# A change to a kernel

A Trainium2 kernel in raw Bass. Each change is traced through the code before it is run; then its result is given, and at the end why.

## The inputs

The reference program's inputs, by name, type and shape:

~~~text
x: float32 [32, 56, 128]
ctx_1024: float32 [32, 1500, 128]
L0_attn_w_qkv: float32 [384, 128]
L0_attn_w_proj: float32 [128, 128]
L0_attn_b_proj: float32 [128]
L0_xattn_wq: float32 [128, 128]
L0_xattn_wk: float32 [128, 128]
L0_xattn_wv: float32 [128, 128]
L0_xattn_w_proj: float32 [128, 128]
L0_xattn_b_proj: float32 [128]
L0_ffn_bn_gamma: float32 [128]
L0_ffn_bn_beta: float32 [128]
L0_ffn_w_q: float32 [2048, 128]
L0_ffn_keys_p: float32 [8, 32, 2, 128]
L0_ffn_down: float32 [8192, 128]
L0_ffn_up: float32 [8192, 128]
~~~

## The kernel

This version passes the check below. Parts that the changes do not touch are left out, as marked.

~~~python
import concourse.bass as bass
from concourse import mybir
from contextlib import ExitStack
F32 = mybir.dt.float32
F16 = mybir.dt.float16
U16 = mybir.dt.uint16
U32 = mybir.dt.uint32
ALU = mybir.AluOpType
ACT = mybir.ActivationFunctionType
AX = mybir.AxisListType
B, T, C = 32, 56, 128
CTX = 1500
HEADS, HD = 16, 8
NH, NK, TOPK = 8, 32, 8
TP = 64
PAIRS = B // 2
AHEAD = 3
LOOPED = PAIRS - 2 * AHEAD
TOK = B * T
VW = 2 * HD + 2
ROWS = 125
NT = CTX // ROWS
BANK = 512
TG = 4
NG = NT // TG
RING = 4
TURNS_AHEAD = 3
TILE = 128
DUOS = TOK // (2 * TILE)
EXPERTS = NK * NK
U, V = 128, 8
HK = NH * TOPK
NCAND = 20
SPANS = ((0, 1, 8, 0), (1, 1, 4, 8), (2, 2, 2, 12), (4, 4, 1, 16))
MARKED = ((0, 4, 0), (4, 12, 8), (12, 16, 4), (16, 20, 16))
FULL, LATE = 12, TOPK // 2
LN_EPS = 1e-5
BN_EPS = 1e-5
W_UP = 16384.0
PACK_A = [("wq", C), ("wqs", C), ("wk", C), ("wks", C), ("ident", C), ("wv", C), ("cos", 2 * TP), ("sin", 2 * TP),
          ("slot", 4), ("bias1", C), ("wproj", C), ("xwq", C), ("xwk", C), ("xwv", C), ("xproj", C),
          ("bias2", C), ("gamma", 1), ("beta", 1)]
ROW_GROUPS = ((0, 2), (2, 8), (8, PAIRS))
PACK_B = [("keys", 2 * NH * NK), ("down", EXPERTS), ("up", EXPERTS)]
def columns(pack):
    at, out = 0, {}
    for name, n in pack:
        out[name] = (at, at + n)
        at += n
    return out, at
class Chain:
    def __init__(self, eng, sem):
        self.eng, self.sem, self.base, self.n = eng, sem, 0, 0
    def did(self, ins):
        ins.then_inc(self.sem, 1)
        self.n += 1
        return ins
    def wait(self, but=0):
        self.eng.wait_ge(self.sem, self.base + self.n - but)
    def wait_apart(self, stand, but=0):
        self.wait(but)
        self.eng.sem_inc(stand, 1)
    def enter(self, i, per_pass):
        self.start, self.per_pass = self.n, per_pass
        self.base = i * per_pass
    def leave(self, passes):
        assert self.n - self.start == self.per_pass, (self.n - self.start, self.per_pass)
        self.n, self.base = self.start + self.per_pass * passes, 0
def decoder_block(nc, x, zeros, ctx, ctx_t, pack_a, pack_b, pack_q, out):
# ... lines 70 to 72 left out
    with ExitStack() as stack:
        def sb(name, shape, dt=F32):
            return stack.enter_context(nc.sbuf_tensor(name, shape, dt))
        def sem(name):
            return stack.enter_context(nc.semaphore(name))
        KA = sb("KA", [128, na])
        KB = sb("KB", [128, nb])
        def wa(name):
            return KA[:, ca[name][0]:ca[name][1]]
        def wb(name):
            return KB[:, cb[name][0]:cb[name][1]]
        ident = wa("ident")
        XA = sb("XA", [128, 4 * PAIRS * C])
        def xpart(n):
            return XA[:, n * PAIRS * C:(n + 1) * PAIRS * C].rearrange("p (a c) -> p a c", c=C)
# ... lines 88 to 94 left out
        XT = sb("XT", [128, 2 * TOK])
# ... lines 96 to 104 left out
        CTXF = 2 * NT * C
        ARENA = RING * CTXF + 6 * CTX + NT * 128 + 256
        AR = sb("AR", [128, ARENA])
        used = [0]
        def take(n):
            at = used[0]
            used[0] += n
            assert used[0] <= ARENA, (used[0], ARENA)
            return AR[:, at:at + n]
# ... lines 114 to 136 left out
        gelu = take(V * TOK).rearrange("p (v n) -> p v n", v=V)
        pick_u = take(U * TILE // 2).bitcast(F16).rearrange("p (n u) -> p n u", u=U)
# ... lines 139 to 154 left out
        cand = sb("cand", [128, 2, NH, NCAND])
        cexp = sb("cexp", [128, NCAND, 2, NH])
        best = sb("best", [128, 2, NH, TOPK])
        pos = sb("pos", [128, 2, NH, TOPK], U16)
        hit = xn_[:, :, :].rearrange("p a c -> p (a c)")[:, 0:NCAND * HK].bitcast(F16).rearrange("p (c t k) -> p c t k", c=NCAND, t=2)
        ident16 = sb("ident16", [128, 128], F16)
        weight = sb("weight", [128, 2, HK])
        eT = sb("eT", [128, TILE, 2], U16)
        eu = sb("eu", [128, TILE, 2], U16)
        eu8 = sb("eu8", [128, TILE, V], U16)
        ev = sb("ev", [128, TILE], U16)
        halves = sb("halves", [128, TILE, 2], F16)
        w_lo, w_hi = halves[:, :, 0], halves[:, :, 1]
        both = halves[:, :, :].rearrange("p n w -> p (n w)").bitcast(F32)
        pick_v = sb("pick_v", [128, V, TILE], F16)
        placed = sb("placed", [128, 2 * V, TILE], F32)
        parts16 = placed[:, :, :].rearrange("p v n -> p (v n)").bitcast(F16).rearrange("p (v n w) -> p v n w", v=2 * V, w=2)
        b_lo, b_hi = parts16[:, :, :, 0], parts16[:, :, :, 1]
        act_w = x2[:, :, :].rearrange("p a c -> p (a c)").rearrange("p (t v n) -> p t v n", t=2, v=V)
        iota_v = sb("iota_v", [128, V, TILE], U16)
        iota_u = sb("iota_u", [128, V], U16)
        iota_c = sb("iota_c", [128, NCAND, HK], U16)
        res = sb("res", [128, 2, C])
        PS = stack.enter_context(nc.psum_tensor("PS", [128, 8, BANK], F32))
        ground = x2[:, 0:4, :].rearrange("p a c -> p (a c)")
        X_BANKS = (5, 5, 4, 4)
        Q_BANKS = (0, 4, 4, 4)
        HALF = PAIRS // 2
        P_BANKS = (5, 6, 3)
        O_BANK = 7
        def y_bank(p):
            return O_BANK if isinstance(p, int) and p == PAIRS - 1 else 4
        TURNS = ((1, 0, 0), (1, 1, 1), (1, 2, 2), (0, 0, 4), (0, 1, 5), (0, 2, 6), (1, 3, 3), (0, 3, 0))
        def bank(n, a=0, b=BANK):
            return PS[:, n, a:b]
# ... lines 190 to 202 left out
        def _(sp):
            sp.sem_inc(s["out_done"], 16)
            rows_out = out.rearrange("b t c -> (b t) c")
            for b in range(2):
                sp.dma_start(x0[b * TP + T:(b + 1) * TP, :, :], zeros).then_inc(s["pads_in"], 16)
            rows_in = x.rearrange("(a b) t c -> b t a c", b=2)
            def load_rows(n):
                half = slice(*ROW_GROUPS[n])
                for b in range(2):
                    sp.dma_start(x0[b * TP:b * TP + T, half, :], rows_in[b, :, half, :]).then_inc(s[f"x_in{n}"], 16)
            load_rows(0)
            load_rows(1)
            load_rows(2)
            sp.dma_start(KA[:, first_a:na], pack_a[:, first_a:na]).then_inc(s["ka2_in"], 16)
            def load(p):
                sp.dma_start(ring_rows[p % RING], ctx[p]).then_inc(s[f"ctx{p % RING}"], 16)
            def load_turned(p):
                n = p % TURNS_AHEAD
                sp.dma_start(turned_rows[n], ctx_t[p]).then_inc(s[f"cT_in{n}"], 16)
            for p in range(RING):
                load(p)
                if p < TURNS_AHEAD - 1:
                    load_turned(p)
            sp.dma_start(KB[:, :], pack_b).then_inc(s["kb_in"], 16)
            sp.wait_ge(s["bias_added"], PAIRS)
            sp.dma_start(fwq, pack_q).then_inc(s["kb_in"], 16)
            sp.wait_ge(s["x1_done"], PAIRS)
            load_turned(TURNS_AHEAD - 1)
            for p in range(TURNS_AHEAD, PAIRS):
                sp.wait_ge(s["s2_psum"], p - TURNS_AHEAD + 1)
                load_turned(p)
                if p >= RING:
                    sp.wait_ge(s["o2_psum"], p - RING + 1)
                    load(p)
            with sp.Fori(0, DUOS - 1) as i:
                sp.wait_ge(s["res_ready"], i + 2)
                sp.dma_start(rows_out[bass.ds(i * 2 * TILE, 2 * TILE), :].rearrange("(t p) c -> p t c", p=TILE),
                             res[:, :, :]).then_inc(s["out_done"], 16)
            for t in range(2):
                sp.wait_ge(s["res_ready"], DUOS + 1 + t)
                sp.dma_start(rows_out[TOK - (2 - t) * TILE:TOK - (1 - t) * TILE, :], res[:, t, :]).then_inc(s["out_done"], 16)
            sp.wait_ge(s["out_done"], 16 * DUOS + 32)
        @block.gpsimd
        def _(pool):
# ... lines 247 to 254 left out
            for n in range(2):
                ch.did(nc.gpsimd.memset(vx[n][TP:128, :, :, 2 * HD + 1:VW], 1.0))
            ch.wait()
            pool.sem_inc(s["zeros_done"], 1)
            pool.wait_ge(s["ka_in"], 16)
            for name in ("pads_in", "x_in0", "x_in1", "x_in2"):
                pool.wait_ge(s[name], 32)
            def rotate(p, par):
                pool.wait_ge(s["rope_ready"], p + 1)
                pool.sem_inc(s["apart_pool"], 1)
                nc.gpsimd.tensor_tensor(rot_q[par], rope[:, 0:128], rope[:, 256:384], ALU.add).then_inc(s["rot_q_ready"], 1)
                nc.gpsimd.tensor_tensor(x1[:, bass.ds(p, 1), :], x0[:, bass.ds(p, 1), :],
                                        wa("bias1").rearrange("p (o c) -> p o c", o=1), ALU.add).then_inc(s["bias_added"], 1)
            rotate(0, 0)
            rotate(1, 1)
            with pool.Fori(1, PAIRS // 2) as i:
                for j in range(2):
                    rotate(2 * i + j, j)
            pool.wait_ge(s["x1_done"], PAIRS)
            ch.did(nc.gpsimd.memset(placed[:, :, :], 0.0))
            ch.did(nc.gpsimd.iota(iota_v[:, :, :], pattern=[[1, V], [0, TILE]], base=0, channel_multiplier=0))
            ch.did(nc.gpsimd.iota(iota_u[:, :], pattern=[[1, V]], base=0, channel_multiplier=0))
            for c0, c1, first in MARKED:
                ch.did(nc.gpsimd.iota(iota_c[:, c0:c1, :], pattern=[[1, c1 - c0], [0, HK]], base=first, channel_multiplier=0))
            ch.did(nc.gpsimd.tensor_copy(ident16[:, :], ident))
            ch.wait()
            pool.sem_inc(s["iota_done"], 1)
            pool.wait_ge(s["t_copied"], 12)
            nc.gpsimd.memset(hit[:, FULL:NCAND, :, :], 0.0).then_inc(s["iota_done"], 1)
            def numbers(i, t):
                pool.wait_ge(s["index_ready"], 2 * i + (t + 1))
                if t == 0 and not (isinstance(i, int) and i == 0):
                    pool.wait_ge(s["picks"], i)
                pool.sem_inc(s["apart_pool"], 1)
                ch.did(nc.gpsimd.tensor_scalar(idf[:, t, 0], idx[:, t, 0], float(NK), 0.0, ALU.mult, ALU.add))
                ch.did(nc.gpsimd.tensor_copy(idf[:, t, 1], idx[:, t, 1]))
                ch.wait()
                ch.did(nc.gpsimd.tensor_tensor(
                    cexp[:, :, t, :].rearrange("p (a b) h -> p a b h", b=4)[:, 0:4:3],
                    idf[:, t, 0, :, 0:1].rearrange("p h (a o) -> p a o h", o=1).to_broadcast([128, 2, 4, NH]),
                    idf[:, t, 1, :, :].rearrange("p h (a b) -> p a b h", a=2), ALU.add))
                for a0, na_, nb_, at in ((1, 1, 4, 4), (2, 2, 2, 8), (4, 4, 1, 16)):
# ... lines 297 to 300 left out
            def last_numbers():
                numbers(DUOS - 1, 1)
                ch.wait()
                pool.sem_inc(s["last_cexp"], 1)
            def experts(i, t):
                if t == 0:
                    pool.wait_ge(s["cand_ready"], 2 * i + 2)
                ch.wait()
                pool.wait_ge(s["hit_ready"], 2 * i + (t + 1))
                for c0, c1, k0 in ((0, FULL, 0), (FULL, NCAND, LATE)):
                    h4 = hit[:, c0:c1, t, :].rearrange("p c (h k) -> p c h k", h=NH)[:, :, :, k0:TOPK]
                    last = nc.gpsimd.tensor_tensor(h4, h4, cexp[:, c0:c1, t, :].rearrange("p c (h o) -> p c h o", o=1).to_broadcast([128, c1 - c0, NH, TOPK - k0]),
                                                   ALU.mult)
                last.then_inc(s["expert_ready"], 1)
            def mix(i, gated, tiles=2):
                pool.wait_ge(s["mix_copied"], 2 * i + 2)
                pool.wait_ge(s["h_done"], (V // 2) * (i + 1))
                if gated:
                    pool.wait_ge(s["cand_ready"], 2 * i + 5)
                pool.sem_inc(s["apart_pool"], 1)
                for t in range(tiles):
                    nc.gpsimd.tensor_tensor(act_w[:, t], act_w[:, t], gelu[:, :, bass.ds(i * 2 * TILE + t * TILE, TILE)], ALU.mult).then_inc(s["mixed"], 1)
            def round_ahead(i):
                for t in range(2):
                    numbers(i, t)
                    experts(i, t)
            round_ahead(0)
            round_ahead(1)
            def duo(i, ahead=True):
                mix(i - 1, ahead)
                if ahead:
                    round_ahead(i + 1)
# ... lines 333 to 342 left out
        def within(p):
            return not isinstance(p, int) or 0 <= p < PAIRS
        def after(p, n):
            return not isinstance(p, int) or p >= n
        def before(i, n):
            return not isinstance(i, int) or i + n < DUOS
        def at(p, n):
            return isinstance(p, int) and p == n
        def self_attention(eng, step, chain=None, per_pass=0):
            for p in range(-AHEAD, AHEAD):
                step(p, p % 2)
            with eng.Fori(0, LOOPED // 2) as i:
                if chain:
                    chain.enter(i, per_pass)
                for j in range(2):
                    step(2 * i + (AHEAD + j), (AHEAD + j) % 2)
            if chain:
                chain.leave(LOOPED // 2)
            for p in range(AHEAD + LOOPED, PAIRS + 2):
                step(p, p % 2)
        @block.scalar
        def _(act):
            act.dma_start(KA[:, 0:first_a], pack_a[:, 0:first_a]).then_inc(s["ka_in"], 16)
            def table_ahead(n, function):
                nc.scalar.activation(spare[:, n:n + 1], ident[:, 0:1], function)
            def first_deviations(n):
                half = slice(*ROW_GROUPS[n])
                act.wait_ge(s["ln1_var"], n + 1)
                nc.scalar.activation(rstd[:, half], veps[:, half], ACT.Sqrt).then_inc(s["ln1_std"], 1)
            first_deviations(0)
            act.sem_inc(s["res_ready"], 1)
            act.wait_ge(s["zeros_done"], 1)
            def softmax(p, par):
                act.wait_ge(s["s1_read"], p + 1)
                nc.scalar.activation(prob1[par][:, :, 0:T], prob1[par][:, :, 0:T], ACT.Exp, scale=HD ** -0.5).then_inc(s["p1_ready"], 1)
            def att_copy(p):
                act.wait_ge(s["attT_psum"], p + 1)
                nc.scalar.activation(attT, bank(7, 0, 128), ACT.Copy).then_inc(s["attT_ready"], 1)
            def values(p, par):
                act.wait_ge(s["v_psum"], p + 1)
                if after(p, 2):
                    act.wait_ge(s["o1_psum"], p - 1)
                for a in range(2):
                    r = slice(a * TP, (a + 1) * TP)
                    nc.scalar.activation(vx[par][r, :, :, a * HD:(a + 1) * HD], bank(5, 0, 128)[r].rearrange("p (b h d) -> p b h d", b=2, d=HD),
                                         ACT.Copy).then_inc(s["vx_ready"], 1)
            def row_copy(p, par):
                act.wait_ge(s["xcT_psum"], p + 1)
                nc.scalar.activation(xcT[par], bank(6, 256, 384), ACT.Copy).then_inc(s["xcT_ready"], 1)
            def prob_copy(p):
                for g in range(2):
                    act.wait_ge(s["p1T_psum"], 2 * p + (g + 1))
                    nc.scalar.activation(prob1T[:, 4 * g:4 * g + 4, :], bank(3 + g).rearrange("p (h n) -> p h n", h=4), ACT.Copy).then_inc(s["p1T_ready"], 1)
            def step1(p, par):
                if within(p - 1):
# ... lines 398 to 403 left out
                if at(p, PAIRS - 3):
                    act.wait_ge(s["folded"], 2)
                    for n, dst in enumerate((A2, Wvp)):
                        nc.scalar.activation(dst[:, :], bank(5, 256 + n * 128, 384 + n * 128), ACT.Copy).then_inc(s["fold_copied"], 1)
                if at(p, PAIRS - 2):
                    deviations(0, HALF, 1)
# ... lines 410 to 423 left out
            def deviations(p0, p1, n):
                act.wait_ge(s["ln_var"], n)
                nc.scalar.activation(rstd[:, p0:p1], veps[:, p0:p1], ACT.Sqrt).then_inc(s["ln_std"], 1)
            def rows_copy(g):
                act.wait_ge(s["t_psum"], g + 1)
                nc.scalar.activation(xl2T[:, g * BANK:(g + 1) * BANK], bank(X_BANKS[g]), ACT.Copy).then_inc(s["t_copied"], 1)
            def queries_copy(g):
                act.wait_ge(s["q2_psum"], g + 1)
                nc.scalar.activation(q2T[:, g * BANK:(g + 1) * BANK], bank(Q_BANKS[g]), ACT.Copy).then_inc(s["q2_copied"], 1)
            def prob_copies(p):
                for g in (0, 1):
                    act.wait_ge(s["p2T_psum"], NG * p + (g + 1))
                    nc.scalar.activation(prob2T[0:ROWS, g * TG:(g + 1) * TG, :],
                                         bank(P_BANKS[g])[0:ROWS, :].rearrange("p (t n) -> p t n", t=TG),
                                         ACT.Copy).then_inc(s["p2T_a"], 1)
            def exps(p, par):
                act.wait_ge(s["m2_ready"], p + 1)
                nc.scalar.activation(prob2[par].rearrange("p (g m) -> p g m", g=NG), PS[:, 0:NG, 0:TG * ROWS], ACT.Exp,
                                     bias=nb2[:, 0:1], scale=0.25, accum_out=sum2[:, par:par + 1]).then_inc(s["p2_ready"], 1)
            def out_copy(p):
                act.wait_ge(s["o2T_psum"], p + 1)
                nc.scalar.activation(oT, bank(y_bank(p), 128, 256), ACT.Copy).then_inc(s["oT_ready"], 1)
            self_attention(act, step1)
            rows_copy(1)
# ... lines 448 to 452 left out
            def step(p, par):
                out_copy(p - 1)
                prob_copies(p)
                exps(p + 1, 1 - par)
# ... lines 457 to 467 left out
            table_ahead(0, ACT.Sqrt)
            def token_copies(n0, n1):
                for n in range(n0, n1):
                    normal, g, b = TURNS[n]
                    act.wait_ge(s["t_psum"], 4 + n + 1)
                    nc.scalar.activation((xlT if normal else x2T)[:, g * 448:(g + 1) * 448].rearrange("p (a t) -> p a t", t=T),
                                         bank(b).rearrange("p (a t) -> p a t", t=TP)[:, :, 0:T], ACT.Copy).then_inc(s["t_copied"], 1)
            token_copies(0, 2)
            out_copy(15)
# ... lines 477 to 481 left out
            act.wait_ge(s["folded"], 3)
            nc.scalar.activation(Wsim[:, :], bank(7), ACT.Copy).then_inc(s["fold_copied"], 1)
            token_copies(7, 8)
            act.wait_ge(s["bn_ready"], 1)
            def normed(i, t):
                act.wait_ge(s["sim_psum"], 2 * i + (t + 1))
                nc.scalar.activation(xbn[:, t, :], xlT[:, bass.ds(i * 2 * TILE + t * TILE, TILE)], ACT.Identity,
                                     scale=bsc[:, 2:3], bias=bsc[:, 3:4]).then_inc(s["xbn_ready"], 1)
            def weights(i, t):
                act.wait_ge(s["best_ready"], 2 * i + (t + 1))
                if after(i, 1) and t == 0:
                    act.wait_ge(s["ew_psum"], i)
                nc.scalar.activation(weight[:, t, :].rearrange("p (h k) -> p h k", h=NH), best[:, t], ACT.Sigmoid).then_inc(s["weight_ready"], 1)
            def mix_copies(i, b0, b1):
                for b in range(b0, b1):
                    act.wait_ge(s["bank_spread"], 4 * i + (b + 1))
                    last = nc.scalar.activation(act_w[:, :, :, b * 32:(b + 1) * 32].rearrange("p t v n -> p (t v) n"),
                                                bank(b).rearrange("p (n w) -> p w n", w=2 * V), ACT.Copy, scale=1.0 / W_UP)
                last.then_inc(s["mix_copied"], 1)
            def weights_between(i):
                mix_copies(i, 0, 3)
                weights(i + 1, 1)
                mix_copies(i, 3, 4)
            def last_rows():
                act.wait_ge(s["out_done"], 16 * (DUOS - 1) + 16)
                for t in range(2):
                    act.wait_ge(s["out_psum"], DUOS + t)
                    nc.scalar.activation(res[:, t, :], bank(4 + t, 0, 128), ACT.Copy).then_inc(s["res_ready"], 1)
            def rows(i):
                act.wait_ge(s["out_psum"], i + 1)
                act.wait_ge(s["out_done"], 16 * i + 16)
                nc.scalar.activation(res[:, :, :], bank(7, 0, 256).rearrange("p (t c) -> p t c", t=2), ACT.Copy).then_inc(s["res_ready"], 1)
            def residual(i):
                for t in range(2):
                    last = nc.scalar.activation(x2s[:, t, :], x2T[:, bass.ds(i * 2 * TILE + t * TILE, TILE)], ACT.Copy)
                last.then_inc(s["x2s_ready"], 1)
            def gelus(i):
                for r in range(V // 2):
                    act.wait_ge(s["h_psum"], (V // 2) * i + (r + 1))
                    nc.scalar.activation(gelu[:, 2 * r:2 * r + 2, bass.ds(i * 2 * TILE, 2 * TILE)],
                                         bank(r).rearrange("p (v n) -> p v n", v=2), ACT.Gelu).then_inc(s["h_done"], 1)
            def expert_copies(i):
                act.wait_ge(s["ew_psum"], i + 1)
                nc.scalar.activation(eT[:, :, :], bank(6, 0, 128).rearrange("p (n o) -> p n o", o=1).to_broadcast([128, TILE, 2]), ACT.Copy)
                nc.scalar.activation(w_hi, bank(6, 128, 256), ACT.Copy, scale=W_UP).then_inc(s["ew_copied"], 1)
            def first_u(i):
                act.wait_ge(s["eu8_ready"], i + 1)
                nc.scalar.activation(pick_u[:, :, 0:V], eu8[:, :, :], ACT.Relu, scale=-1.0, bias=1.0)
                nc.scalar.activation(pick_u[:, :, U - V:U], eu8[:, :, :], ACT.Relu, bias=last_u[:, 0:1]).then_inc(s["first_u"], 1)
            def duo(i):
                if before(i, 2):
# ... lines 533 to 560 left out
        def _(dve):
            ch = Chain(dve, s["dve"])
            def aggregates(p0, p1):
                ch.wait()
                for p in range(p0, p1):
                    ch.did(nc.vector.bn_aggr(mv[:, p, :], stats[:, p, :]))
            def variances(done, p0=0, p1=PAIRS):
                ch.wait()
                nc.vector.tensor_scalar_add(veps[:, p0:p1], mv[:, p0:p1, 1], LN_EPS).then_inc(s[done], 1)
            def pair_stats(src, p):
                ch.did(nc.vector.bn_stats(stats[:, bass.ds(p, 1), :].rearrange("p o c -> p (o c)"), src[:, bass.ds(p, 1), :].rearrange("p o c -> p (o c)")))
            def inverse(p0, p1):
                ch.did(nc.vector.reciprocal(rstd[:, p0:p1], rstd[:, p0:p1]))
                ch.wait()
            def layer_norm(src, p0, p1):
                for p in range(p0, p1):
                    last = nc.vector.tensor_scalar(xn_[:, p, :], src[:, p, :], mv[:, p, 0:1], rstd[:, p:p + 1], ALU.subtract, ALU.mult)
                    if p % 4 == 3 or p == p1 - 1:
                        last.then_inc(s["ln_done"], 1)
                    else:
                        last.then_inc(s["dve"], 1)
                        ch.n += 1
# ... lines 583 to 586 left out
            def first_norm(n):
                a, z = ROW_GROUPS[n]
                dve.wait_ge(s[f"x_in{n}"], 32)
                for p in range(a, z):
                    ch.did(nc.vector.bn_stats(stats[:, p, :], x0[:, p, :]))
                aggregates(a, z)
                variances("ln1_var", a, z)
            def first_inverse(n):
                dve.wait_ge(s["ln1_std"], n + 1)
                inverse(*ROW_GROUPS[n])
# ... lines 597 to 599 left out
            def normed(p, par):
                nc.vector.tensor_scalar(xc[par], x0[:, bass.ds(p, 1), :].rearrange("p o c -> p (o c)"), mv[:, bass.ds(p, 1), 0],
                                        rstd[:, bass.ds(p, 1)], ALU.subtract, ALU.mult).then_inc(s["xc_ready"], 1)
            def rotate(p, par):
                dve.wait_ge(s["qk_psum"], p + 1)
                if after(p, 1):
                    dve.wait_ge(s["rot_q_ready"], p)
                nc.vector.tensor_tensor(rope.rearrange("p (t r n) -> p t r n", t=2, r=2), bank(0).rearrange("p (t r n) -> p t r n", t=2, r=2),
                                        KA[:, ca["cos"][0]:ca["sin"][1]].rearrange("p (t o n) -> p t o n", t=2, o=1).to_broadcast([128, 2, 2, 128]),
                                        ALU.mult).then_inc(s["rope_ready"], 1)
                dve.wait_ge(s["rope_ready"], p + 1)
                if after(p, 1):
                    dve.wait_ge(s["kx_ready"], p)
                ch.did(nc.vector.tensor_tensor(rot_k, rope[:, 128:256], rope[:, 384:512], ALU.add))
                ch.wait()
                nc.vector.tensor_tensor(kx[par], rot_k.rearrange("p (o n) -> p o n", o=1).to_broadcast([128, 4, 128]),
                                        wa("slot").rearrange("p (g o) -> p g o", o=1).to_broadcast([128, 4, 128]), ALU.mult).then_inc(s["kx_ready"], 1)
            def softmax(p, par):
                dve.wait_ge(s["s1_psum"], p + 1)
                S = PS[:, 1:3, :].rearrange("p b (h k) -> p (b h) k", k=TP)[:, :, 0:T]
                ch.did(nc.vector.tensor_reduce(neg1[:, :], S, AX.X, ALU.max, negate=True))
                ch.wait()
                nc.vector.tensor_tensor(prob1[par][:, :, 0:T], S, neg1[:, :].rearrange("p (h o) -> p h o", o=1).to_broadcast([128, HEADS, T]),
                                        ALU.add).then_inc(s["s1_read"], 1)
            def normalise1(p):
                dve.wait_ge(s["o1_psum"], p + 1)
                o = bank(6, 0, HEADS // 2 * VW).rearrange("p (h d) -> p h d", d=VW)
                ch.did(nc.vector.reciprocal(inv1[:, :].rearrange("p (h a) -> p h a", a=2), o[:, :, 2 * HD:VW]))
                ch.wait()
                nc.vector.tensor_tensor(att.rearrange("p (h a d) -> p h a d", a=2, d=HD), o[:, :, 0:2 * HD].rearrange("p h (a d) -> p h a d", a=2),
                                        inv1[:, :].rearrange("p (h a o) -> p h a o", a=2, o=1).to_broadcast([128, HEADS // 2, 2, HD]),
                                        ALU.mult).then_inc(s["att_ready"], 1)
            def residual1(p):
                dve.wait_ge(s["y1_psum"], p + 1)
                dve.wait_ge(s["bias_added"], p + 1)
                nc.vector.tensor_tensor(x1[:, bass.ds(p, 1), :], bank(7, 128, 256).rearrange("p (o n) -> p o n", o=1),
                                        x1[:, bass.ds(p, 1), :], ALU.add).then_inc(s["x1_done"], 1)
                dve.wait_ge(s["x1_done"], p + 1)
                pair_stats(x1, p)
            def maximum(p):
                dve.wait_ge(s["s2_psum"], p + 1)
                ch.did(nc.vector.tensor_reduce(max2[:, :], PS[:, 0:NG, 0:TG * ROWS], AX.XY, ALU.max))
                ch.wait()
                nc.vector.tensor_scalar_mul(nb2[:, :], max2[:, :], -0.25).then_inc(s["m2_ready"], 1)
# ... lines 644 to 673 left out
            def prob_copy(p, par):
                dve.wait_ge(s["p2_ready"], p + 1)
                nc.vector.reciprocal(inv2[:, par:par + 1], sum2[:, par:par + 1]).then_inc(s["dve"], 1)
                ch.n += 1
                dve.wait_ge(s["p2T_psum"], NG * p + 3)
                nc.vector.tensor_copy(prob2T[0:ROWS, 2 * TG:3 * TG, :],
                                      bank(P_BANKS[2])[0:ROWS, :].rearrange("p (t n) -> p t n", t=TG)).then_inc(s["p2T_d"], 1)
            def residual(p, par):
                dve.wait_ge(s["y2_psum"], p + 1)
                nc.vector.tensor_tensor(x2[:, bass.ds(p, 1), :], bank(y_bank(p), 256, 384).rearrange("p (o n) -> p o n", o=1),
                                        x1[:, bass.ds(p, 1), :], ALU.add).then_inc(s["x2_done"], 1)
                dve.wait_ge(s["x2_done"], p + 2)
                pair_stats(x2, p)
            def normalise(p, par):
                dve.wait_ge(s["o2_psum"], p + 1)
                nc.vector.tensor_scalar(o2, bank(7, 0, 128), inv2[:, par:par + 1], None, ALU.mult).then_inc(s["o2_ready"], 1)
            def second_bias(p0, p1):
                half = x1[:, p0:p1, :]
                dve.wait_ge(s["ln_done"], p1 // 4)
                ch.did(nc.vector.tensor_tensor(half, half, wa("bias2").rearrange("p (o c) -> p o c", o=1).to_broadcast([128, p1 - p0, C]), ALU.add))
                ch.wait()
# ... lines 695 to 705 left out
            def step(p, par):
                normalise(p - 1, 1 - par)
                maximum(p + 1)
                residual(p - 1, 1 - par)
                prob_copy(p, par)
# ... lines 711 to 734 left out
            def token_stats(g):
                dve.wait_ge(s["t_copied"], 4 + TURNS.index((1, g, g)) + 1)
                ch.did(nc.vector.bn_stats(bst[:, g, :], xlT[:, g * 448:(g + 1) * 448]))
# ... lines 738 to 768 left out
                def places(a, h0, h1):
                    for h in range(h0, h1):
                        ch.did(nc.vector.max_index(i_t[:, a, h, :], v_t[:, a, h, :], sim[:, a, h, :]))
# ... lines 772 to 801 left out
            def mark(i, t, but=0):
                ch.wait(but)
                if after(i, 1):
                    dve.wait_ge(s["ew_psum"], i)
                nc.vector.tensor_tensor(
                    hit[:, 0:FULL, t, :], pos[:, t].rearrange("p (o h) k -> p o (h k)", o=1).to_broadcast([128, FULL, HK]),
                    iota_c[:, 0:FULL, :], ALU.is_equal)
                nc.vector.tensor_tensor(
                    hit[:, FULL:NCAND, t, :].rearrange("p c (h k) -> p c h k", h=NH)[:, :, :, LATE:TOPK],
                    pos[:, t].rearrange("p (o h) k -> p o h k", o=1)[:, :, :, LATE:TOPK].to_broadcast([128, NCAND - FULL, NH, TOPK - LATE]),
                    iota_c[:, FULL:NCAND, :].rearrange("p c (h k) -> p c h k", h=NH)[:, :, :, LATE:TOPK], ALU.is_equal).then_inc(s["hit_ready"], 1)
            def parts(i):
                dve.wait_ge(s["ew_copied"], i + 1)
                ch.did(nc.vector.scalar_tensor_tensor(w_lo, bank(6, 128, 256), W_UP, w_hi, ALU.mult, ALU.subtract))
                ch.did(nc.vector.tensor_single_scalar(ev[:, :], eT[:, :, 0], V - 1, op=ALU.bitwise_and))
                ch.did(nc.vector.tensor_single_scalar(eu[:, :, :], eT[:, :, :], V.bit_length() - 1, op=ALU.logical_shift_right))
            def words(pairs):
                return pairs.bitcast(U32)
            def picks(i):
                if after(i, 1):
                    dve.wait_ge(s["bank_spread"], 4 * i)
                ch.wait()
                dve.sem_inc(s["ew_read"], 1)
                ch.did(nc.vector.tensor_tensor(pick_v[:, :, :], ev[:, :].rearrange("p (o n) -> p o n", o=1).to_broadcast([128, V, TILE]),
                                               iota_v[:, :, :], ALU.is_equal))
                nc.vector.tensor_tensor(words(eu8[:, :, :].rearrange("p n v -> p (n v)")).rearrange("p (n v) -> p n v", v=V // 2),
                                        words(eu[:, :, :].rearrange("p n w -> p (n w)")).rearrange("p (n o) -> p n o", o=1).to_broadcast([128, TILE, V // 2]),
                                        words(iota_u[:, :]).rearrange("p (o v) -> p o v", o=1).to_broadcast([128, TILE, V // 2]), ALU.bitwise_xor).then_inc(s["eu8_ready"], 1)
                ch.wait()
                for t in range(2):
                    r = slice(t * HK, (t + 1) * HK)
                    ch.did(nc.vector.tensor_tensor(placed[r, t * V:(t + 1) * V, :], pick_v[r, :, :],
                                                   both[r, :].rearrange("p (o n) -> p o n", o=1).to_broadcast([HK, V, TILE]), ALU.mult))
                dve.wait_ge(s["eu8_ready"], i + 1)
                parts_of = 1 if before(i, 1) else 2
                for h in range(parts_of):
                    n = slice(h * TILE // parts_of, (h + 1) * TILE // parts_of)
                    for a in range(1, U // V - 1):
                        last = nc.vector.tensor_single_scalar(pick_u[:, n, a * V:(a + 1) * V], eu8[:, n, :], a * V, op=ALU.is_equal)
                        if a < U // V - 2:
                            ch.did(last)
                    last.then_inc(s["picks"], 1)
            dve.wait_ge(s["iota_done"], 1)
            for t in range(2):
                best_keys(0, t)
                if t == 0:
                    dve.wait_ge(s["iota_done"], 2)
                mark(0, t)
            def duo(i):
                best_keys(i + 1, 0)
                parts(i)
                mark(i + 1, 0, but=3)
                picks(i)
                best_keys(i + 1, 1)
                mark(i + 1, 1)
# ... lines 857 to 859 left out
            dve.wait_ge(s["hit_ready"], 2 * DUOS)
            dve.sem_inc(s["apart"], 1)
            for c0, c1, k0 in ((0, FULL, 0), (FULL, NCAND, LATE)):
                h4 = hit[:, c0:c1, 1, :].rearrange("p c (h k) -> p c h k", h=NH)[:, :, :, k0:TOPK]
                last = nc.vector.tensor_tensor(h4, h4, cexp[:, c0:c1, 1, :].rearrange("p c (h o) -> p c h o", o=1).to_broadcast([128, c1 - c0, NH, TOPK - k0]),
                                               ALU.mult)
            last.then_inc(s["expert_ready"], 1)
            dve.wait_ge(s["mix_copied"], 2 * (DUOS - 1))
            dve.wait_ge(s["h_done"], (V // 2) * (DUOS - 1))
            nc.vector.tensor_tensor(act_w[:, 1], act_w[:, 1], gelu[:, :, TOK - 3 * TILE:TOK - 2 * TILE], ALU.mult).then_inc(s["last_mixed"], 1)
            parts(DUOS - 1)
            picks(DUOS - 1)
            dve.wait_ge(s["h_done"], (V // 2) * DUOS)
            for b in range(4):
                dve.wait_ge(s["bank_spread"], 4 * (DUOS - 1) + b + 1)
                for t in range(2):
                    n0 = (DUOS - 1) * 2 * TILE + t * TILE + b * 32
                    last = nc.vector.scalar_tensor_tensor(
                        act_w[:, t, :, b * 32:(b + 1) * 32], bank(b).rearrange("p (n t v) -> p t v n", t=2, v=V)[:, t], 1.0 / W_UP,
                        gelu[:, :, n0:n0 + 32], ALU.mult, ALU.mult)
                    last.then_inc(s["last_mixed" if b == 3 else "dve"], 1)
                    ch.n += b < 3
                if b == 2:
                    ch.wait()
        @block.tensor
        def _(pe):
            mm = nc.tensor.matmul
            one = dict(start=True, stop=True)
            def keep_busy(n):
                for _ in range(n):
                    mm(bank(7), ground[:, 0:128], ground, **one)
            pe.wait_ge(s["ground_done"], 1)
            keep_busy(5)
            pe.wait_ge(s["ka_in"], 16)
            def projections(p, par):
                pe.wait_ge(s["xcT_ready"], p + 1)
                if after(p, 1):
                    pe.wait_ge(s["rope_ready"], p)
                for n, w in enumerate(("wq", "wk", "wqs", "wks")):
                    last = mm(bank(0, n * 128, n * 128 + 128), wa(w), xcT[par], **one)
                last.then_inc(s["qk_psum"], 1)
            def turn1(p):
                pe.wait_ge(s["att_ready"], p + 1)
                if after(p, 1):
                    pe.wait_ge(s["x1_done"], p)
                nc.tensor.transpose(bank(7, 0, 128), att, ident).then_inc(s["attT_psum"], 1)
            def values(p, par):
                if after(p, 1):
                    pe.wait_ge(s["vx_ready"], 2 * p)
                for b in range(2):
                    for a in range(2):
                        last = mm(bank(5, b * 64, b * 64 + 64)[a * TP:(a + 1) * TP, :], xcT[par][:, b * TP:(b + 1) * TP],
                                  wa("wv")[:, a * 64:a * 64 + 64], **one)
                last.then_inc(s["v_psum"], 1)
            def turn_rows(p, par):
                pe.wait_ge(s["xc_ready"], p + 1)
                if after(p, 5):
                    pe.wait_ge(s["att_ready"], p - 3)
                nc.tensor.transpose(bank(6, 256, 384), xc[par], ident).then_inc(s["xcT_psum"], 1)
            def scores1(p, par, half):
                if half == 0:
                    pe.wait_ge(s["rot_q_ready"], p + 1)
# ... lines 922 to 935 left out
            def project1(p):
                pe.wait_ge(s["attT_ready"], p + 1)
                mm(bank(7, 128, 256), attT, wa("wproj"), **one).then_inc(s["y1_psum"], 1)
            def prob_transposes(p, par):
                pe.wait_ge(s["p1_ready"], p + 1)
                for h in range(HEADS // 2):
                    last = nc.tensor.transpose(bank(3 + h // 4, (h % 4) * 128, (h % 4) * 128 + 128),
                                               prob1[par][:, 2 * h:2 * h + 2, :].rearrange("p h k -> p (h k)"), ident)
                    if h % 4 == 3:
                        last.then_inc(s["p1T_psum"], 1)
            def products1(p, par):
                pe.wait_ge(s["xcT_ready"], min(p + 4, PAIRS) if isinstance(p, int) else p + 4)
                pe.wait_ge(s["vx_ready"], 2 * p + 2)
                for h in range(HEADS // 2):
                    if h % 4 == 0:
                        pe.wait_ge(s["p1T_ready"], 2 * p + (1 + h // 4))
                    for b in range(2):
                        last = mm(bank(6, h * VW, (h + 1) * VW)[b * TP:(b + 1) * TP, :],
                                  prob1T[:, h, b * TP:(b + 1) * TP], vx[par][:, b, h, :], **one)
                last.then_inc(s["o1_psum"], 1)
            def fold_projections():
                mm(bank(5, 256, 384), wa("xwq"), wa("xwk"), **one).then_inc(s["folded"], 1)
                mm(bank(5, 384, 512), wa("xwv"), wa("xproj"), **one).then_inc(s["folded"], 1)
            def fold_keys(n0, n1):
                pe.wait_ge(s["kb_in"], 32)
                for n in range(n0, n1):
                    last = mm(bank(7, n * NK, (n + 1) * NK), fwq[:, n * C:(n + 1) * C], wb("keys")[:, n * NK:(n + 1) * NK], **one)
                if n1 == 2 * NH:
                    last.then_inc(s["folded"], 1)
            def turn_four(g):
                pe.wait_ge(s["ln_done"], g + 1)
                if g == 0:
                    pe.wait_ge(s["vx_ready"], 2 * PAIRS)
                elif g == 1:
                    pe.wait_ge(s["t_copied"], 1)
                else:
                    pe.wait_ge(s["x2_done"], 2 * g - 2)
                for a in range(4):
                    last = nc.tensor.transpose(bank(X_BANKS[g], a * 128, a * 128 + 128), xn_[:, 4 * g + a, :], ident)
                last.then_inc(s["t_psum"], 1)
            def queries(g):
                pe.wait_ge(s["t_copied"], g + 1)
                if g == 0:
                    pe.wait_ge(s["fold_copied"], 2)
                elif g == 1:
                    pe.wait_ge(s["p1T_ready"], 2 * PAIRS)
                else:
                    pe.wait_ge(s["x2_done"], 2 * g - 1)
                mm(bank(Q_BANKS[g]), A2[:, :], xl2T[:, g * BANK:(g + 1) * BANK], **one).then_inc(s["q2_psum"], 1)
            def step(p, par):
                if at(p, 1):
# ... lines 987 to 1033 left out
            def prob_turns(p):
                pe.wait_ge(s["p2_ready"], p + 1)
                for g in range(NG):
                    for k in range(TG):
                        t = g * TG + k
                        last = nc.tensor.transpose(bank(P_BANKS[g], k * 128, k * 128 + 128)[0:ROWS, :],
                                                   prob2[p % 2][:, t * ROWS:(t + 1) * ROWS], ident)
                    last.then_inc(s["p2T_psum"], 1)
# ... lines 1042 to 1054 left out
            def turn(p):
                pe.wait_ge(s["o2_ready"], p + 1)
                if p:
                    pe.wait_ge(s["x2_done"], p + 1)
                if p in (0, 2, 4):
                    pe.wait_ge(s["q2_copied"], 2 + p // 2)
                elif p in (1, 3):
                    pe.wait_ge(s["t_copied"], 3 + p // 2)
                nc.tensor.transpose(bank(y_bank(p), 128, 256), o2, ident).then_inc(s["o2T_psum"], 1)
            def project(p):
                pe.wait_ge(s["oT_ready"], p + 1)
                mm(bank(y_bank(p), 256, 384), oT, Wvp[:, :], **one).then_inc(s["y2_psum"], 1)
            self_attention(pe, step)
            scores(1, (0, 1, 2))
# ... lines 1069 to 1087 left out
            project(PAIRS - 2)
            def token_turns(n0, n1):
                for n in range(n0, n1):
                    normal, g, b = TURNS[n]
# ... lines 1092 to 1114 left out
            def hidden(i):
                if not (isinstance(i, int) and i < 2):
                    pe.wait_ge(s["mix_copied"], 2 * i - 2)
                elif i == 1:
                    pe.wait_ge(s["h_done"], V // 2)
                for r in range(V // 2):
                    for k in range(2):
                        v = 2 * r + k
                        last = mm(bank(r, k * 256, k * 256 + 256), wb("down")[:, v * U:(v + 1) * U],
                                  xlT[:, bass.ds(i * 2 * TILE, 2 * TILE)], **one)
                    last.then_inc(s["h_psum"], 1)
            def key_scores(i, t):
                pe.wait_ge(s["xbn_ready"], 2 * i + (t + 1))
                pe.wait_ge(s["sim_read"], 2 * i + (t + 1))
                mm(bank(4 + t), xbn[:, t, :], Wsim[:, :], **one).then_inc(s["sim_psum"], 1)
            def weight_transpose(i):
                pe.wait_ge(s["weight_ready"], 2 * i + 2)
                if after(i, 1):
                    pe.wait_ge(s["ew_read"], i)
                nc.tensor.transpose(bank(6, 128, 256), weight[:, :, :].rearrange("p t k -> p (t k)"), ident)
            def expert_transposes(i):
                pe.wait_ge(s["expert_ready"], 2 * i + 2)
                for n in range(NCAND):
                    last = mm(bank(6, 0, 128), hit[:, n, :, :].rearrange("p t k -> p (t k)"), ident16[:, :], start=n == 0, stop=n == NCAND - 1)
                last.then_inc(s["ew_psum"], 1)
            def spread(i):
                pe.wait_ge(s["picks"], i + 1)
                pe.wait_ge(s["first_u"], i + 1)
                final = not before(i, 1)
                if after(i, 1):
                    pe.wait_ge(s["mix_copied"], 2 * i)
                pe.wait_ge(s["h_done"], (V // 2) * (i + 2) if before(i, 1) else (V // 2) * DUOS)
                for n in range(TILE):
                    if final and n == TILE // 2:
                        pe.wait_ge(s["picks"], i + 2)
                    o = bank(n // 32, (n % 32) * 16, (n % 32) * 16 + 16)
                    mm(o, pick_u[:, n, :], b_hi[:, :, n], start=True, stop=False)
                    last = mm(o, pick_u[:, n, :], b_lo[:, :, n], start=False, stop=True)
                    if n % 32 == 31:
                        last.then_inc(s["bank_spread"], 1)
            def gather(i):
                pe.wait_ge(s["x2s_ready"], i + 1)
                pe.wait_ge(s["res_ready"], i + 1)
                for t in range(2):
                    o = bank(7, t * 128, t * 128 + 128) if before(i, 1) else bank(4 + t, 0, 128)
                    mm(o, x2s[:, t, :], ident, start=True, stop=False)
                    if before(i, 2) or (before(i, 1) and t == 0):
                        pe.wait_ge(s["mixed"], 2 * i + (t + 1))
                    else:
                        pe.wait_ge(s["last_mixed"], 1 if before(i, 1) else 2 + t)
                    for v in range(V):
                        last = mm(o, act_w[:, t, v, :], wb("up")[:, v * C:(v + 1) * C], start=False, stop=v == V - 1)
                    if t or not before(i, 1):
                        last.then_inc(s["out_psum"], 1)
            def duo(i):
                weight_transpose(i)
                if before(i, 1):
                    key_scores(i + 1, 1)
                expert_transposes(i)
                if before(i, 1):
                    hidden(i + 1)
                if after(i, 1):
                    gather(i - 1)
                if before(i, 2):
                    key_scores(i + 2, 0)
                spread(i)
# ... lines 1181 to 1206 left out
def kernel(**inputs):
# ... lines 1208 to 1214 left out
    row = lambda b: np.broadcast_to(b[None, :], (128, C))
# ... lines 1216 to 1238 left out
    args = [nc.dram_tensor(n, v.shape, mybir.dt.from_np(v.dtype), kind="ExternalInput").ap() for n, v in arrays.items()]
    out = nc.dram_tensor("out", (B, T, C), F32, kind="ExternalOutput").ap()
# ... lines 1241 to 1244 left out
~~~

## The check

Each version is built for the chip and then run in the instruction-level simulator with its race detector on. The run must end, and the outputs must be finite and agree with the reference within bounds. A version can fail by a data race, a semaphore race, a deadlock, NaN or inf, wrong values, a read of memory that it has not written, or a refusal by the build. The simulator fills memory that was never written with NaN and refuses most reads of bytes that still belong to an earlier tile.

## Change 1, to the kernel above

~~~diff
--- before.py
+++ after.py
@@ -167,8 +167,8 @@
         w_lo, w_hi = halves[:, :, 0], halves[:, :, 1]
         both = halves[:, :, :].rearrange("p n w -> p (n w)").bitcast(F32)
         pick_v = sb("pick_v", [128, V, TILE], F16)
-        placed = sb("placed", [128, 2 * V, TILE], F32)
-        parts16 = placed[:, :, :].rearrange("p v n -> p (v n)").bitcast(F16).rearrange("p (v n w) -> p v n w", v=2 * V, w=2)
+        placed = sb("placed", [128, V, TILE], F32)
+        parts16 = placed[:, :, :].rearrange("p v n -> p (v n)").bitcast(F16).rearrange("p (v n w) -> p v n w", v=V, w=2)
         b_lo, b_hi = parts16[:, :, :, 0], parts16[:, :, :, 1]
         act_w = x2[:, :, :].rearrange("p a c -> p (a c)").rearrange("p (t v n) -> p t v n", t=2, v=V)
         iota_v = sb("iota_v", [128, V, TILE], U16)
@@ -271,7 +271,6 @@
                 for j in range(2):
                     rotate(2 * i + j, j)
             pool.wait_ge(s["x1_done"], PAIRS)
-            ch.did(nc.gpsimd.memset(placed[:, :, :], 0.0))
             ch.did(nc.gpsimd.iota(iota_v[:, :, :], pattern=[[1, V], [0, TILE]], base=0, channel_multiplier=0))
             ch.did(nc.gpsimd.iota(iota_u[:, :], pattern=[[1, V]], base=0, channel_multiplier=0))
             for c0, c1, first in MARKED:
@@ -828,10 +827,8 @@
                                         words(eu[:, :, :].rearrange("p n w -> p (n w)")).rearrange("p (n o) -> p n o", o=1).to_broadcast([128, TILE, V // 2]),
                                         words(iota_u[:, :]).rearrange("p (o v) -> p o v", o=1).to_broadcast([128, TILE, V // 2]), ALU.bitwise_xor).then_inc(s["eu8_ready"], 1)
                 ch.wait()
-                for t in range(2):
-                    r = slice(t * HK, (t + 1) * HK)
-                    ch.did(nc.vector.tensor_tensor(placed[r, t * V:(t + 1) * V, :], pick_v[r, :, :],
-                                                   both[r, :].rearrange("p (o n) -> p o n", o=1).to_broadcast([HK, V, TILE]), ALU.mult))
+                ch.did(nc.vector.tensor_tensor(placed[:, :, :], pick_v[:, :, :],
+                                               both.rearrange("p (o n) -> p o n", o=1).to_broadcast([128, V, TILE]), ALU.mult))
                 dve.wait_ge(s["eu8_ready"], i + 1)
                 parts_of = 1 if before(i, 1) else 2
                 for h in range(parts_of):
@@ -1147,9 +1144,11 @@
                 for n in range(TILE):
                     if final and n == TILE // 2:
                         pe.wait_ge(s["picks"], i + 2)
-                    o = bank(n // 32, (n % 32) * 16, (n % 32) * 16 + 16)
-                    mm(o, pick_u[:, n, :], b_hi[:, :, n], start=True, stop=False)
-                    last = mm(o, pick_u[:, n, :], b_lo[:, :, n], start=False, stop=True)
+                    for part, start in ((b_hi, True), (b_lo, False)):
+                        for t in range(2):
+                            r = slice(t * HK, (t + 1) * HK)
+                            at = (n % 32) * 16 + t * V
+                            last = mm(bank(n // 32, at, at + V), pick_u[r, n, :], part[r, :, n], start=start, stop=not start)
                     if n % 32 == 31:
                         last.then_inc(s["bank_spread"], 1)
             def gather(i):
~~~

### Trace

1. The hunks, in order.
 - Hunk 1: `placed` shrinks from [128, 16, 128] to [128, 8, 128] F32; the `parts16` view uses v=V, and `b_lo`/`b_hi` follow it.
 - Hunk 2: the Pool `memset` of `placed` and its chain increment go.
 - Hunk 3: the two half-partition multiplies in `picks` become one over 128 partitions; one chain increment fewer per call.
 - Hunk 4: in `spread`, two K=128 matmuls of 16 columns per token become four K=64 matmuls of 8 columns. The order is hi t=0, hi t=1, lo t=0, lo t=1. PSUM banks 0 to 3 and `bank_spread` are involved.

2. Shapes of hunk 1. `placed` holds 8*128 = 1024 words per partition, or 2048 halves. `"p (v n w) -> p v n w", v=V, w=2` gives n = 2048/16 = 128 = TILE. `part[r, :, n]` is then [64, 8] with a step of 256 halves, the same step as before. SBUF use falls by 4 KiB per partition. The view closes.

3. Does any byte of `placed` stay unwritten once the memset has gone? The new multiply writes `placed[:, :, :]`, all 128 partitions, all V, all TILE. Its inputs are `pick_v[:, :, :]`, written in the same `picks` call over [128, V, TILE], and `both`, whose halves are `w_hi` (ScalarE, `expert_copies`) and `w_lo` (DVE, `parts`). `dve.wait_ge(s["ew_copied"], i + 1)` covers the first, and the `ch.wait()` before the multiply covers `w_lo` and `pick_v`. The old zeros served only the off-diagonal blocks, and the new matmuls never read those. Closed: no unwritten read.

4. Operands of the multiply. `both` is [128, 128] F32; `"p (o n) -> p o n"` and the broadcast give [128, 8, 128], matching the output. All SBUF operands start at partition 0. The 0/1 mask times the packed word is the same arithmetic as before, over the same partitions taken in one instruction.

5. Chain counts. On Pool the removed `ch.did` precedes `ch.wait()` and `pool.sem_inc(s["iota_done"], 1)`, so n drops with the increments and `iota_done` still gains one. On DVE, `picks` makes one increment fewer, again together with its count. `mark(i + 1, 0, but=3)` follows `parts(i)`, which makes three increments; neither changed. Would a fixed `per_pass` in DVE's duo loop now disagree? The three lines after DVE's `duo` are left out. A hardware loop with `enter`, a call and `leave` takes at least four lines, so nothing printed shows such a constant; the point is not fully verified.

6. Is `placed` complete before `spread` reads it? `spread(i)` waits `pe.wait_ge(s["picks"], i + 1)`. The `picks` increment is on the last mask instruction, not on the multiply. The final mask carrying it is issued after the multiply on DVE's strict FIFO. The Trainium skill's VectorE page warns that the pipeline flush is no data fence for the next instruction, and says one intervening DVE operation removes the stale read. Here 14 mask instructions (a = 1 to 14) follow the multiply, and the printed completion chain contains no wait between them. The structure matches the former second multiply, whose result had the same run of instructions behind it; the diff adds no shorter path. For reuse, `dve.wait_ge(s["bank_spread"], 4 * i)` precedes the rewrite: for i = 1 it needs 4, i.e. all four banks of duo 0. The increment sits on the last of each bank's matmuls, and matmuls complete in order. Closed.

7. Placement of the outputs. For n = 0: `at` = 0 for t = 0 and 8 for t = 1. For n = 17: 272 and 280. For n = 127: bank 3, 31*16 = 496 and 504, ending at 512. Readers use `"p (n w) -> p w n", w=2 * V` with w = t*8 + v, the same layout. Local `at` shadows the helper `at(p, n)`, which `spread` never calls. The stationary operand `pick_u[r, n, :]` is [64, 128] and the moving one is [64, 8]; both start at partition 0 or 64, and the outputs cover all 128 partitions. These are legal shapes.

8. Do the four matmuls add up right? In the old code hi carried `start=True`, and lo with `start=False` followed at once, so one group closed before the next opened. The new order for n = 0 in bank 0:
 - hi t=0, start=True: clears the bits, writes columns 0 to 7, sets their bits.
 - hi t=1, start=True: writes columns 8 to 15.
 - lo t=0, start=False, to columns 0 to 7.
 - lo t=1, start=False, to columns 8 to 15.
 The Trainium skill's PSUM page states that a starting matmul clears the written-bits over the whole 2 KiB bank for every quadrant it writes, whichever columns it names. Both outputs cover all four quadrants of bank 0. So the second line clears the bits of columns 0 to 7, and the third overwrites them instead of adding.

9. Following the values. Columns 0 to 7 end as the lo product alone; hi is lost. Columns 8 to 15 keep their bits after line two, since lo t=0 starts nothing, so they sum hi and lo properly. At n = 1 the start clears bits again but keeps the finished data. The middle trip n = 64 (bank 2, columns 0 and 8) and n = 127 (bank 3, columns 496 and 504) behave alike. Every t = 0 token is hit, in every duo.

10. Size of the loss. `w_hi` is fp16 of weight * 16384, and `w_lo` is `W_UP * weight - w_hi`, the fp16 rounding remainder, at most about 1/2048 of the value. `mix_copies` takes the bank times 1/W_UP into `act_w[:, 0]`, so the gate for t = 0 falls to almost nothing. `gather` then adds nearly no expert output to `x2s`. Half of the 1792 tokens lose the expert term. Zeros and remainders are finite, so no NaN arises.

11. Row tiles. The t = 0 operands start at partition 0 and the t = 1 ones at 64, with K = 64, so consecutive matmuls sit in different row tiles and write the same bank and quadrants. The Trainium skill's PSUM page says two such writes can collide on the chip and that software must keep them apart; no wait stands between them. This is a second, real hazard. It depends on overlap in time, and whether the race detector follows row tiles within one engine's queue is not stated.

12. Weighing. The bit clearing in step 8 is certain on every schedule, from the first token of `spread(0)`; the row-tile conflict of step 11 is possible and would be reported as a bank conflict if it is modelled. Buffers, waits and layout close. The forecast is finite but wrong outputs, with the row-tile conflict as the main alternative.

Verdict before the run: it gives wrong values (chance of passing: 5 in 100).

### Result

The version failed with a data race.

~~~text
PsumBankConflict: PSUM bank conflict (core 0): PE WRITE(PS) and the earlier PE WRITE(PS) both use PSUM bank 0, partitions 0-31, and nothing orders them: the earlier instruction is PE instruction #1516 and engine PE is only synchronized with PE instructions through #1514. PSUM collision: two Tensor Engine matmuls from different row tiles (stationary operands at SBUF partitions 0 and 64, tiling mode 64x128) write the same PSUM bank quadrant (partitions 0-127 and 0-127) without ordering. The PE array runs different row tiles of one tiling mode concurrently; on trn2 this is NRT error 1004 (PSUM_COLLISION) at 4 or more fp32 columns per matmul and silently wrong sums at 1-2 columns.
Prior Instruction I-4718 :  PE Matmult wait:S[h_done]>=8 out=[dt.float32@PS_set:[[4096, 128], [1, 8]]] in=[dt.float16@placed_set+1:[[2048, 64], [256, 8]], dt.float16@AR_set+28672:[[46160, 64], [1, 128]]] start_tensor_calc=True stop_tensor_calc=False tile_size=(64, 128) tile_position=(0, 0) 
Current Instruction I-4719 :  PE Matmult out=[dt.float32@PS_set+8:[[4096, 128], [1, 8]]] in=[dt.float16@placed_set+131073:[[2048, 64], [256, 8]], dt.float16@AR_set+2982912:[[46160, 64], [1, 128]]] start_tensor_calc=True stop_tensor_calc=False tile_size=(64, 128) tile_position=(64, 0) 
~~~

## Trying a fix

Step 11 found it: #1516 (I-4719, partition 64, column 8) follows I-4718 (partition 0, column 0) into bank 0 unordered. Each row tile needs its own banks, with readers following; closing hi and lo together per token also cures step 8.

~~~diff
--- before.py
+++ after.py
@@ -495,6 +495,7 @@
                 for b in range(b0, b1):
                     act.wait_ge(s["bank_spread"], 4 * i + (b + 1))
-                    last = nc.scalar.activation(act_w[:, :, :, b * 32:(b + 1) * 32].rearrange("p t v n -> p (t v) n"),
-                                                bank(b).rearrange("p (n w) -> p w n", w=2 * V), ACT.Copy, scale=1.0 / W_UP)
+                    h, t = divmod(b, 2)
+                    last = nc.scalar.activation(act_w[:, t, :, h * 64:(h + 1) * 64],
+                                                bank(b).rearrange("p (n v) -> p v n", v=V), ACT.Copy, scale=1.0 / W_UP)
                 last.then_inc(s["mix_copied"], 1)
             def weights_between(i):
@@ -870,12 +871,12 @@
             for b in range(4):
                 dve.wait_ge(s["bank_spread"], 4 * (DUOS - 1) + b + 1)
-                for t in range(2):
-                    n0 = (DUOS - 1) * 2 * TILE + t * TILE + b * 32
-                    last = nc.vector.scalar_tensor_tensor(
-                        act_w[:, t, :, b * 32:(b + 1) * 32], bank(b).rearrange("p (n t v) -> p t v n", t=2, v=V)[:, t], 1.0 / W_UP,
-                        gelu[:, :, n0:n0 + 32], ALU.mult, ALU.mult)
-                    last.then_inc(s["last_mixed" if b == 3 else "dve"], 1)
-                    ch.n += b < 3
-                if b == 2:
+                h, t = divmod(b, 2)
+                n0 = (DUOS - 1) * 2 * TILE + t * TILE + h * 64
+                last = nc.vector.scalar_tensor_tensor(
+                    act_w[:, t, :, h * 64:(h + 1) * 64], bank(b).rearrange("p (n v) -> p v n", v=V), 1.0 / W_UP,
+                    gelu[:, :, n0:n0 + 64], ALU.mult, ALU.mult)
+                last.then_inc(s["last_mixed" if b >= 2 else "dve"], 1)
+                ch.n += b < 2
+                if b == 1:
                     ch.wait()
         @block.tensor
@@ -1142,14 +1143,15 @@
                     pe.wait_ge(s["mix_copied"], 2 * i)
                 pe.wait_ge(s["h_done"], (V // 2) * (i + 2) if before(i, 1) else (V // 2) * DUOS)
-                for n in range(TILE):
-                    if final and n == TILE // 2:
+                for b in range(4):
+                    h, t = divmod(b, 2)
+                    r = slice(t * HK, (t + 1) * HK)
+                    if final and b == 2:
                         pe.wait_ge(s["picks"], i + 2)
-                    for part, start in ((b_hi, True), (b_lo, False)):
-                        for t in range(2):
-                            r = slice(t * HK, (t + 1) * HK)
-                            at = (n % 32) * 16 + t * V
-                            last = mm(bank(n // 32, at, at + V), pick_u[r, n, :], part[r, :, n], start=start, stop=not start)
-                    if n % 32 == 31:
-                        last.then_inc(s["bank_spread"], 1)
+                    for k in range(64):
+                        n = h * 64 + k
+                        o = bank(b, k * V, (k + 1) * V)
+                        mm(o, pick_u[r, n, :], b_hi[r, :, n], start=True, stop=False)
+                        last = mm(o, pick_u[r, n, :], b_lo[r, :, n], start=False, stop=True)
+                    last.then_inc(s["bank_spread"], 1)
             def gather(i):
                 pe.wait_ge(s["x2s_ready"], i + 1)
~~~

Banks 0 and 2 take only t = 0, banks 1 and 3 only t = 1, 64 tokens of 8 columns each, exactly 512. Four bank_spread increments remain, and both printed readers use the new layout. At the tail, last_mixed still reaches 2 for t = 0 and 3 for t = 1, with the chain wait before bank 2. Left-out readers of these banks, or a stricter view of concurrent row tiles, are the remaining risks; passing is likely. Chance of passing: 85 in 100.

The patched version passed the check.

The pass confirms the new bank split under the race detector and the output comparison; the patched version was not run on a chip. No run tested the reader hunks alone, or the step 8 fault alone.

The first try's `#1516 (I-4719` is false: "the earlier instruction is PE instruction #1516" makes it I-4718. Its "Each row tile needs its own banks" is too strong, since a wait would also order the writes.

The patch cures the fault without a new wait. It gives up alternating the row tiles at every token.

## Why change 1 failed

The deciding rule is in the message: different row tiles of one tiling mode run concurrently, so they must not write one bank and quadrant unordered. Disjoint columns do not help, and at 8 fp32 columns a chip is harmed too.

Before the change, every matmul of `spread` took all 128 partitions against the zero-padded `placed`, so there was one row tile.

The trace in hindsight. Step 11 had the very pair and the page's warning, but step 12 ranked it as only "possible" because it "depends on overlap in time". A race detector looks for a missing order, not for an actual overlap, and the order was missing in the printed lines. The conflict comes at the second matmul of n=0; the value loss of step 8 needs the third matmul, so the conflict is met first.

Step 8 follows from the PSUM page, and steps 9 and 10 from it and the printed code, but no run showed that loss by itself: the failing run stopped earlier, and the patched version closes hi and lo together for each token.

Step 12 was wrong that "Buffers, waits and layout close": no wait orders the two row tiles' writes, as step 11 had said. Step 6 was wrong that no wait stands between the multiply and the masks: `dve.wait_ge(s["eu8_ready"], i + 1)` does, though it waits for the write of `eu8` and not for the multiply. The completion of `placed` rests on the later `picks` increment in DVE order.

To carry over. When a matmul is split along K into operands of one tiling mode starting at different partitions, check that the resulting row tiles write different PSUM banks or different quadrants, or are ordered by a wait or an explicit drain; disjoint columns of one bank and quadrant are not enough. Check too that no second `start=True` falls in the same bank and quadrant between another group's start and its accumulating matmul.
